# A change to a kernel

A Trainium2 kernel in Tile for eight cores. Each change is traced through the code before it is run; then its result is given, and at the end why.

## The inputs

From the reference program:

~~~python
kernel_name = 'mk_macaron_d1_jaxref_r8_01b902'
~~~

The reference program's inputs, by name, type and shape, before any split over the cores:

~~~text
L0_attn_x: bfloat16 [1, 1024, 256]
L0_attn_ln1_g: bfloat16 [256]
L0_attn_ln1_b: bfloat16 [256]
L0_attn_ln2_g: bfloat16 [256]
L0_attn_ln2_b: bfloat16 [256]
L0_attn_tm_g: bfloat16 [256]
L0_attn_tm_b: bfloat16 [256]
L0_attn_time_decay: bfloat16 [256]
L0_attn_time_first: bfloat16 [256]
L0_attn_Wk: bfloat16 [256, 256]
L0_attn_Wv: bfloat16 [256, 256]
L0_attn_Wr: bfloat16 [256, 256]
L0_attn_Wo: bfloat16 [256, 256]
L0_attn_bo: bfloat16 [256]
L0_attn_cm_g: bfloat16 [256]
L0_attn_cm_b: bfloat16 [256]
L0_attn_Wck: bfloat16 [256, 1024]
L0_attn_Wcv: bfloat16 [1024, 256]
L0_attn_Wcr: bfloat16 [256, 256]
L0_ffn_norm1_w: bfloat16 [256]
L0_ffn_norm2_w: bfloat16 [256]
L0_ffn_wq: bfloat16 [256, 2048]
L0_ffn_wk: bfloat16 [256, 512]
L0_ffn_wv: bfloat16 [256, 512]
L0_ffn_wo: bfloat16 [2048, 256]
L0_ffn_gate_w: bfloat16 [256, 8]
L0_ffn_w1: bfloat16 [8, 256, 512]
L0_ffn_w3: bfloat16 [8, 256, 512]
L0_ffn_w2: bfloat16 [8, 512, 256]
~~~

## The kernel

This version passes the check below.

~~~python
import numpy as np
from concourse import mybir, bass
import concourse.tile as tile
AF = mybir.ActivationFunctionType
OP = mybir.AluOpType
AX = mybir.AxisListType
BF = mybir.dt.bfloat16
F32 = mybir.dt.float32
F32R = mybir.dt.float32r
F16 = mybir.dt.float16
GROUPS = [list(range(8))]
ALL = ("core_a", "core_b", "hbm")
PAIR = ("core_a", "core_b")
def input_shard_spec():
    return {
        "L0_ffn_wq": (None, ALL),
        "L0_ffn_wk": (None, PAIR),
        "L0_ffn_wv": (None, PAIR),
    }
def _rope_tables():
    hd, s, theta = 128, 1024, 1000000.0
    inv = 1.0 / theta ** (np.arange(0, hd, 2, dtype=np.float32) / hd)
    ang = np.arange(s, dtype=np.float32)[None, :] * inv[:, None].astype(np.float32)
    g = float(hd) ** -0.25
    c = np.cos(ang) * g
    sn = np.sin(ang) * g
    return (
        np.concatenate([c, c], 0).astype(np.float32),
        np.concatenate([-sn, sn], 0).astype(np.float32),
    )
def _core_table():
    t = np.zeros((8, 136), np.float32)
    for r in range(8):
        t[r, :128] = 1023 - (128 * r + np.arange(128))
        if r < 7:
            t[r, 128 + r + 1] = 1.0
    return t
def kernel(tc, ins, outs):
    nc = tc.nc
    out = outs[0]
    P = "L0_ffn_"
    A = "L0_attn_"
    from contextlib import ExitStack
    with ExitStack() as es:
        W = es.enter_context(tc.sbuf_pool(name="w", bufs=1))
        T = es.enter_context(tc.sbuf_pool(name="t", bufs=2))
        PS = es.enter_context(tc.psum_pool(name="ps", bufs=2))
        def big(shape, dt=F32):
            return PS.tile(shape, dt, name="big", tag="big", bufs=2)
        def sm(shape, dt=F32, tag="ev"):
            return PS.tile(shape, dt, name=tag, tag=tag, bufs=3 if tag == "ev" else 1)
        junk = W.tile([1, 1], F32, name="junk")
        def table(func, after):
            nc.scalar.activation(junk[:], after, func)
        def warm(lhsT, rhs, n):
            wps = big([128, 512])
            for _ in range(n):
                nc.tensor.matmul(wps[:, :rhs.shape[-1]], lhsT=lhsT, rhs=rhs, start=True, stop=True)
        x8 = W.tile([128, 8, 256], BF, name="x8", tag="tok8")
        x_src = ins[A + "x"][0, :, :].rearrange("(t p) f -> p t f", p=128)
        wk = W.tile([128, 2, 128], BF, name="wk")
        wq = W.tile([128, 2, 256], BF, name="wq")
        wv = W.tile([128, 2, 128], BF, name="wv")
        row1 = W.tile([1, 256], BF, name="row1")
        ct, st = _rope_tables()
        cosT = W.tile([128, 1024], F32, name="cosT")
        sinT = W.tile([128, 1024], F32, name="sinT")
        dct = nc.inline_tensor(ct, name="cos_tab")
        dst_ = nc.inline_tensor(st, name="sin_tab")
        def cols(w):
            return w.rearrange("(k p) c -> p k c", p=128)
        nc.sync.dma_start(out=x8[:, 0:2, :], in_=x_src[:, 0:2, :])
        nc.scalar.dma_start(out=x8[:, 2:4, :], in_=x_src[:, 2:4, :])
        nc.sync.dma_start(out=x8[:, 4:6, :], in_=x_src[:, 4:6, :])
        nc.scalar.dma_start(out=row1[:], in_=ins[P + "norm1_w"][None, :])
        nc.sync.dma_start(out=x8[:, 6:8, :], in_=x_src[:, 6:8, :])
        nc.scalar.dma_start(out=wk[:], in_=cols(ins[P + "wk"]))
        nc.sync.dma_start(out=wq[:], in_=cols(ins[P + "wq"]))
        nc.scalar.dma_start(out=wv[:], in_=cols(ins[P + "wv"]))
        for hf in range(2):
            hs = slice(512 * hf, 512 * hf + 512)
            nc.sync.dma_start(out=cosT[:, hs], in_=dct[:, hs])
            nc.sync.dma_start(out=sinT[:, hs], in_=dst_[:, hs])
        x_in = W.tile([128, 256], BF, name="x_in")
        percore = W.tile([128, 136], F32, name="percore")
        wo = W.tile([128, 16, 256], BF, name="wo")
        gate_b = W.tile([128, 2, 8], BF, name="gate_b")
        w1 = [W.tile([128, 2, 512], BF, name=f"w1_{e}") for e in range(8)]
        w3 = [W.tile([128, 2, 512], BF, name=f"w3_{e}") for e in range(8)]
        w2 = [W.tile([128, 4, 256], BF, name=f"w2_{e}") for e in range(8)]
        SB = {n: W.tile([128, kt, c], BF, name=n) for n, kt, c in (("Wv", 2, 256), ("Wr", 2, 256), ("Wo", 2, 256), ("Wck", 2, 1024), ("Wcv", 8, 256), ("Wcr", 2, 256))}
        Wv, Wr, Wo, Wck, Wcv, Wcr = (SB[n] for n in ("Wv", "Wr", "Wo", "Wck", "Wcv", "Wcr"))
        BC = {n: W.tile([128, 256], BF, name="bc_" + n) for n in ("ln1_g", "ln1_b", "ln2_g", "ln2_b")}
        g1b, b1b, g2b, b2b = (BC[n] for n in ("ln1_g", "ln1_b", "ln2_g", "ln2_b"))
        bo_row = W.tile([1, 256], BF, name="bo_row")
        rows = W.tile([8, 256], BF, name="rows")
        names = [P + "norm1_w", P + "norm2_w", A + "tm_g", A + "tm_b", A + "cm_g", A + "cm_b", A + "time_decay", A + "time_first"]
        def load_expert(e):
            nc.sync.dma_start(out=w1[e][:], in_=cols(ins[P + "w1"][e]))
            nc.sync.dma_start(out=w3[e][:], in_=cols(ins[P + "w3"][e]))
            nc.sync.dma_start(out=w2[e][:], in_=cols(ins[P + "w2"][e]))
        pid = nc.sync.partition_id()
        ctab = nc.inline_tensor(_core_table(), name="core_tab")
        nc.sync.dma_start(out=x_in[:], in_=ins[A + "x"][0, bass.ds(pid * 128, 128), :])
        nc.sync.dma_start(out=wo[:], in_=cols(ins[P + "wo"]))
        load_expert(0)
        nc.sync.dma_start(out=gate_b[:], in_=cols(ins[P + "gate_w"]))
        nc.sync.dma_start(out=percore[:], in_=ctab[bass.ds(pid, 1), :].to_broadcast([128, 136]))
        for i, n in enumerate(names):
            nc.sync.dma_start(out=rows[i:i + 1, :], in_=ins[n][None, :])
        nc.sync.dma_start(out=SB["Wr"][:], in_=cols(ins[A + "Wr"]))
        for e in range(1, 8):
            load_expert(e)
        for n, t in SB.items():
            if n != "Wr":
                nc.sync.dma_start(out=t[:], in_=cols(ins[A + n]))
        for n, t in BC.items():
            nc.sync.dma_start(out=t[:], in_=ins[A + n][None, :].to_broadcast([128, 256]))
        nc.sync.dma_start(out=bo_row[:], in_=ins[A + "bo"][None, :])
        identf = W.tile([128, 128], F32, name="identf")
        nc.gpsimd.memset(identf[:], 0.0)
        nc.gpsimd.affine_select(out=identf[:], in_=identf[:], compare_op=OP.not_equal, fill=1.0, base=0, pattern=[[-1, 128]], channel_multiplier=1)
        identr = W.tile([128, 128], F32R, name="identr")
        nc.gpsimd.tensor_copy(identr[:], identf[:])
        mhalf = W.tile([128, 1], F32, name="mhalf")
        nc.gpsimd.memset(mhalf[:], -0.5)
        mone = W.tile([128, 1], F32, name="mone")
        nc.gpsimd.memset(mone[:], -1.0)
        table(AF.Exp, mhalf[0:1, 0:1])
        maskb = W.tile([128, 128], BF, name="maskb")
        nc.gpsimd.memset(maskb[:], 0.0)
        nc.gpsimd.affine_select(out=maskb[:], in_=maskb[:], compare_op=OP.is_ge, fill=-1e30, base=0, pattern=[[-1, 128]], channel_multiplier=1)
        ident = W.tile([128, 128], F16, name="ident")
        identb = W.tile([128, 128], BF, name="identb")
        nc.gpsimd.tensor_copy(ident[:], identf[:])
        nc.gpsimd.tensor_copy(identb[:], identf[:])
        halfb = W.tile([1, 128], BF, name="halfb")
        nc.gpsimd.memset(halfb[:], 0.5)
        dumb = W.tile([128, 512], F16, name="dumb")
        nc.vector.memset(dumb[:], 0.0)
        vvs = W.tile([128, 8, 130], F16, name="vv")
        nc.gpsimd.memset(vvs[:, :, 128:130], 1.0)
        def two(tag, shape, dt):
            return [W.tile(shape, dt, name=f"{tag}{i}") for i in range(2)]
        warm(dumb[:, 0:128], dumb[:, 0:256], 15)
        def swapped(dst, src, heads, eng):
            d = dst[:].rearrange("p k (h two c) -> p (k h) two c", h=heads, two=2)
            q = src[:].rearrange("p k (h two c) -> p (k h) two c", h=heads, two=2)
            eng(d[:, :, 0, :], q[:, :, 1, :])
            eng(d[:, :, 1, :], q[:, :, 0, :])
        wkf = W.tile([128, 2, 128], F32R, name="wkf")
        wkrf = W.tile([128, 2, 128], F32R, name="wkrf")
        wqf = W.tile([128, 2, 256], F32R, name="wqf")
        wqrf = W.tile([128, 2, 256], F32R, name="wqrf")
        wvf = W.tile([128, 2, 128], F32R, name="wvf")
        nc.scalar.copy(wkf[:], wk[:])
        swapped(wkrf, wk, 1, nc.scalar.copy)
        wqr = W.tile([128, 2, 256], BF, name="wqr")
        wkr = W.tile([128, 2, 128], BF, name="wkr")
        wts = [(wqf, wqrf, wkf, wkrf, wvf), (wq, wqr, wk, wkr, wv)]
        row1f = W.tile([1, 256], F32, name="row1f")
        nc.scalar.copy(row1f[:], row1[:])
        v1ps = sm([128, 2])
        for k in range(2):
            nc.tensor.transpose(v1ps[:, k:k + 1], row1f[:, k * 128:(k + 1) * 128], identf[0:1, 0:1])
        vec1 = W.tile([128, 2], F32, name="vec1")
        nc.vector.tensor_copy(vec1[:], v1ps[:])
        vec = W.tile([128, 2, 8], F32, name="vec")
        N1, N2, TG, TB, CG, CB, TD, TF = range(8)
        gate_f = W.tile([128, 2, 8], F32, name="gate_f")
        omtf = W.tile([128, 2], F32, name="omtf")
        Wra = W.tile([128, 2, 256], F16, name="Wra")
        Wrb = W.tile([128, 2, 256], F16, name="Wrb")
        decT = W.tile([128, 2, 128], F32, name="decT")
        sel = percore[:, 128:136]
        def v(i, k):
            return vec[:, k, i:i + 1]
        def late_setup():
            rows_f = W.tile([8, 256], F32, name="rows_f")
            nc.gpsimd.tensor_copy(rows_f[:], rows[:])
            vps = sm([128, 2, 8])
            for k in range(2):
                nc.tensor.transpose(vps[:, k, :], rows_f[:, k * 128:(k + 1) * 128], identf[0:8, 0:8])
            nc.vector.tensor_copy(vec[:], vps[:])
            for k in range(2):
                nc.scalar.activation(decT[:, k, :], percore[:, 0:128], AF.Exp, scale=v(TD, k))
                nc.gpsimd.tensor_scalar(out=gate_f[:, k, :], in0=gate_b[:, k, :], scalar1=v(N2, k), scalar2=None, op0=OP.mult)
        cos16 = W.tile([128, 1024], F16, name="cos16")
        sin16 = W.tile([128, 1024], F16, name="sin16")
        def later_setup(marker):
            nc.gpsimd.tensor_copy(wqr[0:1, :, 0:1], marker)
            nc.gpsimd.tensor_copy(wkr[0:1, :, 0:1], marker)
            swapped(wqr, wq, 2, nc.gpsimd.tensor_copy)
            swapped(wkr, wk, 1, nc.gpsimd.tensor_copy)
            for t, f in ((cos16, cosT), (sin16, sinT)):
                nc.gpsimd.tensor_copy(t[0:1, 0:2], marker[:, :, 0])
                nc.gpsimd.tensor_copy(t[:], f[:])
            for t in (Wra, Wrb):
                nc.gpsimd.tensor_copy(t[0:1, :, 0:1], marker)
            nc.gpsimd.tensor_scalar(out=omtf[:], in0=vec[:, :, TF], scalar1=-1.0, scalar2=1.0, op0=OP.mult, op1=OP.add)
            for k in range(2):
                nc.gpsimd.tensor_scalar(out=Wra[:, k, :], in0=Wr[:, k, :], scalar1=v(TF, k), scalar2=None, op0=OP.mult)
                nc.gpsimd.tensor_scalar(out=Wrb[:, k, :], in0=Wr[:, k, :], scalar1=omtf[:, k:k + 1], scalar2=None, op0=OP.mult)
        def rpow(dst, src):
            return nc.gpsimd.tensor_tensor(out=dst, in0=src, in1=mhalf[:].to_broadcast(list(src.shape)), op=OP.pow)
        def stats(src):
            s6 = T.tile([128, 6], F32, name="s6")
            nc.vector.bn_stats(s6[:], src)
            mv = T.tile([128, 2], F32, name="mv")
            nc.vector.bn_aggr(mv[:], s6[:])
            return mv
        def rstd(var, mul, add):
            e = T.tile([128, 1], F32, name="rs_e")
            nc.vector.tensor_scalar(out=e[:], in0=var, scalar1=mul, scalar2=add, op0=OP.mult, op1=OP.add)
            r = T.tile([128, 1], F32, name="rs_r", bufs=4)
            rpow(r[:], e[:])
            return r
        def norm_to(dst, src, mv, r):
            nc.vector.tensor_scalar(out=dst, in0=src, scalar1=mv[:, 0:1], scalar2=r[:], op0=OP.subtract, op1=OP.mult)
        IDS = {F32: identf, F32R: identr, F16: ident}
        def transpose2(src, dt):
            res = []
            for k in range(2):
                ps = sm([128, 128], dt, tag=("ev", "sH")[k])
                nc.tensor.transpose(ps[:], src[:, k * 128:(k + 1) * 128], IDS[dt][:])
                res.append(ps)
            return res
        def warm_after(mm, n):
            with tc.issue_after(mm.ins):
                warm(dumb[:, 0:128], dumb[:], n)
        def gather(dst, src):
            with tc.collective(replica_groups=GROUPS, shared_outs=[dst], sems=1) as cc:
                inc = cc.remote_dma_broadcast_einops(dst, src, remote_sem=cc.sems[0], repeat="R p f -> S p R f")
                cc.wait_inc(cc.sems[0], inc, acquire=[dst])
        def alltoall(dst, src):
            with tc.collective(replica_groups=GROUPS, shared_outs=[dst], sems=1) as cc:
                inc = cc.remote_dma_broadcast_einops(dst, src, remote_sem=cc.sems[0], rearrange="R p (S f) -> S p R f")
                cc.wait_inc(cc.sems[0], inc, acquire=[dst])
        norm_done = [None]
        def local_norm(xall):
            xn8s = [W.tile([128, 4, 256], F32R, name=f"xn8_{c}", tag=f"qT{c}") for c in range(2)]
            mv8 = W.tile([128, 8, 2], F32, name="mv8")
            rs, normed, pows = [], [None], []
            for c in range(2):
                cs = slice(4 * c, 4 * c + 4)
                for t in range(4 * c, 4 * c + 4):
                    s6 = T.tile([128, 6], F32, name="s68", bufs=4)
                    nc.vector.bn_stats(s6[:], x8[:, t, :])
                    nc.vector.bn_aggr(mv8[:, t, :], s6[:])
                e = T.tile([128, 4], F32, name="ln_e")
                nc.vector.tensor_scalar(out=e[:], in0=mv8[:, cs, 1], scalar1=1.0 + 1e-5, scalar2=1e-10, op0=OP.mult, op1=OP.add)
                r = T.tile([128, 4], F32, name="ln_r")
                last_pow = rpow(r[:], e[:])
                rs.append(r)
                pows.append(last_pow)
            with tc.issue_after(last_pow.ins):
                nc.gpsimd.tensor_copy(wvf[:], wv[:])
                swapped(wqrf, wq, 2, nc.gpsimd.tensor_copy)
            nc.vector.tensor_copy(wqf[:], wq[:])
            for c in range(2):
                cs = slice(4 * c, 4 * c + 4)
                r = rs[c]
                nb = T.tile([128, 4], F32, name="ln_nb")
                with tc.issue_after(normed[0].ins if c else pows[0].ins):
                    nc.vector.scalar_tensor_tensor(out=nb[:], in0=mv8[:, cs, 0], scalar=-1.0, in1=r[:], op0=OP.mult, op1=OP.mult)
                for i in range(4):
                    t = 4 * c + i
                    if i == 1 or c and i == 3:
                        nc.scalar.activation(xn8s[c][:, i, :], x8[:, t, :], AF.Identity, scale=r[:, i:i + 1], bias=nb[:, i:i + 1])
                    else:
                        normed[0] = nc.vector.tensor_scalar(out=xn8s[c][:, i, :], in0=x8[:, t, :], scalar1=r[:, i:i + 1], scalar2=nb[:, i:i + 1], op0=OP.mult, op1=OP.add)
                pts = [sm([128, 4, 128], F32R) if c else sm([128, 4, 128], F32R, tag=("ev", "sH")[k]) for k in range(2)]
                for i in range(4):
                    for k in range(2):
                        nc.tensor.transpose(pts[k][:, i, :], xn8s[c][:, i, 128 * k:128 * k + 128], identr[:])
                norm_done[0] = nc.vector.tensor_scalar(out=xall[:, cs, 0:128], in0=pts[0][:], scalar1=vec1[:, 0:1], scalar2=None, op0=OP.mult)
                nc.scalar.activation(xall[:, cs, 128:256], pts[1][:], AF.Copy, scale=vec1[:, 1:2])
        def ffn(xs, s):
            XD = F32R if s == 0 else F16
            xall = W.tile([128, 8, 256], XD, name=f"xall{s}", tag="xall")
            if s == 0:
                local_norm(xall)
            else:
                mv = stats(xs)
                r_n = rstd(mv[:, 1:2], 1.0 + 1e-5, 1e-10)
                xn = T.tile([128, 256], XD, name=f"xn{s}", bufs=1)
                norm_to(xn[:], xs, mv, r_n)
                ps = transpose2(xn[:], XD)
                xnT = W.tile([128, 256], XD, name=f"xnT{s}", tag="xnT")
                nc.vector.tensor_scalar(out=xnT[:, 0:128], in0=ps[0][:], scalar1=vec1[:, 0:1], scalar2=None, op0=OP.mult)
                nc.scalar.activation(xnT[:, 128:256], ps[1][:], AF.Copy, scale=vec1[:, 1:2])
                gather(xall[:], xnT[:])
                warm(xnT[:, 0:128], xnT[:], 9)
            h0 = W.tile([128, 256], F32, name=f"h0{s}", tag="h0")
            def residual():
                m = stats(xs) if s == 0 else mv
                norm_to(h0[:], xs, m, rstd(m[:, 1:2], 1.0, 1e-5))
            if s:
                residual()
            wq, wqr, wk, wkr, wv = wts[s]
            xk = [xall[:, :, k * 128:(k + 1) * 128] for k in range(2)]
            kT = W.tile([128, 1024], XD, name=f"kT{s}", tag="kT")
            qT = [W.tile([128, 1024], XD, name=f"qT{s}_{h}", tag=f"qT{h}") for h in range(2)]
            MD = F32 if s == 0 else F16
            cT, sT = (cosT, sinT) if s == 0 else (cos16, sin16)
            def proj(w, wr, dst, c, mode):
                pa, pb = sm([128, 512])[:], big([128, 512])[:]
                for pp, ww in ((pa, w), (pb, wr)):
                    for k in range(2):
                        nc.tensor.matmul(pp, lhsT=ww[k], rhs=xk[k][:, 4 * c:4 * c + 4, :], start=(k == 0), stop=(k == 1))
                cs = slice(512 * c, 512 * c + 512)
                m1 = T.tile([128, 512], MD, name=f"m1{s}", tag="m1")
                m2 = T.tile([128, 512], MD, name=f"m2{s}", tag="m2")
                nc.vector.tensor_mul(m1[:], pa, cT[:, cs])
                if mode == "act":
                    pbs = T.tile([128, 512], MD, name=f"pbs{s}", tag="pbs", bufs=2)
                    nc.scalar.copy(pbs[:], pb)
                    nc.vector.tensor_mul(m2[:], pbs[:], sT[:, cs])
                elif mode in ("pool1", "pool2"):
                    pbs = T.tile([128, 512], MD, name=f"pbs{s}", tag="pbs", bufs=2)
                    nc.scalar.copy(pbs[:], pb)
                    nc.gpsimd.tensor_mul(m2[:], pbs[:], sT[:, cs])
                else:
                    nc.vector.tensor_mul(m2[:], pb, sT[:, cs])
                (nc.vector if mode in ("dve", "act", "pool1") else nc.gpsimd).tensor_add(dst[:, cs], m1[:], m2[:])
            def proj_k(c, mode):
                proj([wk[:, k, :] for k in range(2)], [wkr[:, k, :] for k in range(2)], kT, c, mode)
            def proj_q(h, c, mode):
                hs = slice(128 * h, 128 * h + 128)
                proj([wq[:, k, hs] for k in range(2)], [wqr[:, k, hs] for k in range(2)], qT[h], c, mode)
            def proj_v(c):
                pv = sm([128, 4, 128])
                for j in range(4):
                    for k in range(2):
                        nc.tensor.matmul(pv[:, j, :], lhsT=xk[k][:, 4 * c + j, :], rhs=wv[:, k, :], start=(k == 0), stop=(k == 1))
                nc.scalar.copy(vvs[:, 4 * c:4 * c + 4, 0:128], pv[:])
            osb = [W.tile([128, 8, 128], F16, name=f"osb{s}_{h}", tag=f"osb{h}") for h in range(2)]
            def scores(h, qt):
                nk = qt + 1
                ss = big([128, 1024]) if qt >= 4 else sm([128, 512], tag="sH")
                for c0 in range(0, nk, 4):
                    c1 = min(nk, c0 + 4)
                    last = c1 == nk
                    nc.tensor.matmul(ss[:, c0 * 128:c1 * 128], lhsT=qT[h][:, qt * 128:qt * 128 + 128], rhs=kT[:, c0 * 128:c1 * 128], start=True, stop=not last)
                    if last:
                        nc.tensor.matmul(ss[:, qt * 128:nk * 128], lhsT=identb[:], rhs=maskb[:], start=False, stop=True)
                nm = T.tile([128, 1], F32, name="nm", bufs=4)
                last_max[0] = nc.vector.tensor_reduce(nm[:], ss[:, :nk * 128], axis=AX.X, op=OP.max, negate=True)
                p = T.tile([128, 1024], F16, name="p", bufs=4)
                nc.scalar.activation(p[:, :nk * 128], ss[:, :nk * 128], AF.Exp, bias=nm[:])
                return p
            def flip(h, qt, p):
                nk = qt + 1
                pt = sm([128, 8, 128], F16)
                for j in range(nk):
                    nc.tensor.transpose(pt[:, j, :], p[:, j * 128:j * 128 + 128], ident[:])
                pTs = T.tile([128, 8, 128], F16, name="pTs", bufs=3)
                (nc.scalar.copy if qt in (2, 3, 4) else nc.vector.tensor_copy)(pTs[:, :nk, :], pt[:, :nk, :])
                return pTs
            last_pv = [None]
            last_max = [None]
            def values(h, qt, pTs):
                nk = qt + 1
                po = sm([128, 129])
                for j in range(nk):
                    last_pv[0] = nc.tensor.matmul(po[:], lhsT=pTs[:, j, :], rhs=vvs[:, j, 0:129], start=(j == 0), stop=(j == nk - 1))
                return po
            def collect(po):
                ou = T.tile([128, 129], F32, name="ou", bufs=4)
                nc.scalar.copy(ou[:], po[:])
                return ou
            def normalise(h, qt, ou, eng):
                rd = T.tile([128, 1], F32, name="rd", bufs=4)
                if eng is nc.vector:
                    nc.vector.reciprocal(rd[:], ou[:, 128:129])
                    nc.vector.tensor_scalar(out=osb[h][:, qt, :], in0=ou[:, 0:128], scalar1=rd[:], scalar2=None, op0=OP.mult)
                else:
                    nc.gpsimd.tensor_tensor(out=rd[:], in0=ou[:, 128:129], in1=mone[:], op=OP.pow)
                    nc.gpsimd.tensor_mul(osb[h][:, qt, :], ou[:, 0:128], rd[:].to_broadcast([128, 128]))
            oall = [W.tile([128, 8, 128], F16, name=f"oall{s}_{h}", tag=f"oall{h}") for h in range(2)]
            oaTs = [W.tile([128, 8, 128], F16, name=f"oaT{s}_{h}", tag=f"oaT{h}") for h in range(2)]
            def flip_out(h):
                for g in range(2):
                    pt = sm([128, 4, 128], F16, tag=("ev", "sH")[g])
                    for j in range(4):
                        nc.tensor.transpose(pt[:, j, :], oall[h][:, 4 * g + j, :], ident[:])
                    (nc.vector.tensor_copy if g == 0 else nc.scalar.copy)(oaTs[h][:, 4 * g:4 * g + 4, :], pt[:])
            def add_out(h, dst):
                for r in range(8):
                    nc.tensor.matmul(dst, lhsT=oaTs[h][:, r, :], rhs=wo[:, 2 * r + h, :], start=False, stop=(h == 1 and r == 7))
            units = [(0, qt) for qt in (0, 1, 4, 2, 5, 3, 6)] + [(1, 3), (0, 7)] + [(1, qt) for qt in (2, 7, 1, 6, 0, 5, 4)]
            proj_k(0, "dve" if s == 0 else "act")
            proj_q(0, 0, "pool" if s == 0 else "act")
            proj_v(0)
            proj_k(1, "dve" if s == 0 else "act")
            proj_q(0, 1, "pool1" if s == 0 else "act")
            early = [scores(*units[0]), scores(*units[1])]
            proj_v(1)
            NU = len(units)
            pp_, pT_, po_, ou_ = {}, {}, {}, {}
            E = mybir.EngineType
            for _ in range(1):
                for i in range(-3, NU + 2):
                    if i in (-1, 0):
                        proj_q(1, i + 1, "pool2")
                    if i == 5 and s == 0:
                        late_setup()
                        with tc.issue_after(last_max[0].ins):
                            residual()
                    if 0 <= i - 1 < NU:
                        ou_[i - 1] = collect(po_[i - 1]) if i - 1 < NU - 3 else po_[i - 1]
                    if i + 3 < NU:
                        pp_[i + 3] = early[i + 3] if i < -1 else scores(*units[i + 3])
                    if 0 <= i - 2 < NU:
                        normalise(*units[i - 2], ou_[i - 2], nc.gpsimd if i - 2 < NU - 3 else nc.vector)
                    if 0 <= i + 1 < NU:
                        pT_[i + 1] = flip(*units[i + 1], pp_[i + 1])
                    if 0 <= i < NU:
                        po_[i] = values(*units[i], pT_[i])
                    if i == 10:
                        alltoall(oall[0][:], osb[0][:].rearrange("p a b -> p (a b)"))
            alltoall(oall[1][:], osb[1][:].rearrange("p a b -> p (a b)"))
            table(AF.Silu, osb[1][0:1, 0, 0:1])
            with tc.issue_after(last_pv[0].ins):
                flip_out(0)
                hps = sm([128, 257])
                nc.tensor.matmul(hps[:, 0:256], lhsT=identf[:], rhs=h0[:], start=True, stop=False)
            add_out(0, hps[:, 0:256])
            flip_out(1)
            add_out(1, hps[:, 0:256])
            nc.vector.memset(hps[:, 256:257], (256 * 1e-5) ** 0.5)
            warm(oaTs[1][:, 7, :], dumb[:], 4)
            hh = W.tile([128, 256], F32, name=f"hh{s}", tag="hh")
            sq = T.tile([128, 257], F32, name="sq", bufs=1)
            ms = T.tile([128, 1], F32, name="ms")
            nc.scalar.activation(sq[:], hps[:], AF.Square, scale=1.0 / 16, accum_out=ms[:])
            nc.scalar.copy(hh[:], hps[:, 0:256])
            r2 = T.tile([128, 1], F32, name="r2")
            rpow(r2[:], ms[:])
            pg2 = sm([128, 2, 128])
            for k in range(2):
                nc.tensor.transpose(pg2[:, k, :], hh[:, k * 128:(k + 1) * 128], identf[:])
            hhT = T.tile([128, 2, 128], F32, name="hhT", bufs=1)
            nc.scalar.copy(hhT[:], pg2[:])
            h2 = T.tile([128, 256], F16, name="h2", bufs=1)
            nc.vector.tensor_scalar(out=h2[:], in0=hh[:], scalar1=r2[:], scalar2=None, op0=OP.mult)
            ps = transpose2(h2[:], F16)
            h2b = T.tile([128, 2, 128], F16, name="h2b", bufs=1)
            nc.vector.tensor_scalar(out=h2b[:, 0, :], in0=ps[0][:], scalar1=v(N2, 0), scalar2=None, op0=OP.mult)
            nc.scalar.activation(h2b[:, 1, :], ps[1][:], AF.Copy, scale=v(N2, 1))
            pg = sm([128, 8])
            for k in range(2):
                nc.tensor.matmul(pg[:], lhsT=hhT[:, k, :], rhs=gate_f[:, k, :], start=(k == 0), stop=(k == 1))
            lg = T.tile([128, 8], F32, name="lg")
            nc.vector.tensor_scalar(out=lg[:], in0=pg[:], scalar1=r2[:], scalar2=None, op0=OP.mult)
            m8 = T.tile([128, 8], F32, name="m8")
            nc.vector.max(m8[:], lg[:])
            dd = T.tile([128, 1], F32, name="dd")
            nc.vector.tensor_sub(dd[:], m8[:, 0:1], m8[:, 1:2])
            th = T.tile([128, 1], F32, name="th")
            nc.scalar.activation(th[:], dd[:], AF.Tanh, scale=0.5)
            ga = T.tile([128, 2], F32, name="ga")
            nc.vector.tensor_scalar(out=ga[:, 0:1], in0=th[:], scalar1=-0.25, scalar2=0.25, op0=OP.mult, op1=OP.add)
            nc.vector.tensor_scalar(out=ga[:, 1:2], in0=th[:], scalar1=0.5, scalar2=None, op0=OP.mult)
            wA = T.tile([128, 8], F32, name="wA")
            nc.vector.tensor_scalar(out=wA[:], in0=lg[:], scalar1=m8[:, 1:2], scalar2=ga[:, 0:1], op0=OP.is_ge, op1=OP.mult)
            wB = T.tile([128, 8], F32, name="wB")
            nc.vector.tensor_scalar(out=wB[:], in0=lg[:], scalar1=m8[:, 0:1], scalar2=ga[:, 1:2], op0=OP.is_ge, op1=OP.mult)
            ww = T.tile([128, 8], F32, name="ww")
            nc.vector.tensor_add(ww[:], wA[:], wB[:])
            acc = W.tile([128, 256], F32, name=f"acc{s}", tag="acc")
            nc.vector.scalar_tensor_tensor(out=acc[:], in0=hh[:], scalar=0.5, in1=xs, op0=OP.mult, op1=OP.add)
            res = acc
            def up(e, f0, nf):
                p1 = sm([128, nf, 128], tag=("sH", "ev")[(e + f0 // 2) % 2])
                p3 = sm([128, nf, 128])
                for pp, wx in ((p1, w1[e]), (p3, w3[e])):
                    for f in range(nf):
                        fs = slice((f0 + f) * 128, (f0 + f) * 128 + 128)
                        for k in range(2):
                            nc.tensor.matmul(pp[:, f, :], lhsT=wx[:, k, fs], rhs=h2b[:, k, :], start=(k == 0), stop=(k == 1))
                si = T.tile([128, nf, 128], F16, name="si", tag=f"si{nf}")
                nc.scalar.activation(si[:], p1[:], AF.Silu)
                gg = T.tile([128, nf, 128], F16, name="gg", tag=f"gg{nf}")
                nc.vector.tensor_mul(gg[:], si[:], p3[:])
                return si, gg
            def up_all(e):
                return [(f0, nf, *up(e, f0, nf)) for f0, nf in (((0, 2), (2, 2)) if e == 7 else ((0, 4),))]
            gs = {0: up_all(0)}
            for e in range(8):
                if e < 7:
                    gs[e + 1] = up_all(e + 1)
                if s == 0 and e == 1:
                    later_setup(gs[1][0][3][0:1, 0:2, 0:1])
                py = big([128, 256])
                for f0, nf, _, gg in gs[e]:
                    for f in range(nf):
                        last_w2 = nc.tensor.matmul(py[:], lhsT=gg[:, f, :], rhs=w2[e][:, f0 + f, :], start=(f0 + f == 0), stop=(f0 + f == 3))
                if e == 7 and s == 1:
                    res = W.tile([128, 256], BF, name="fin")
                nc.vector.scalar_tensor_tensor(out=res[:], in0=py[:], scalar=ww[:, e:e + 1], in1=acc[:], op0=OP.mult, op1=OP.add)
            if s == 0:
                table(AF.Exp, gs[7][1][2][0:1, 0, 0:1])
                warm_after(last_w2, 9)
            return res
        def send_halo(dst, src):
            nc.vector.tensor_mul(dst, src[:, None, :].to_broadcast([128, 8, 2]), sel[:, :, None].to_broadcast([128, 8, 2]))
        def recv_sum(dst, src):
            with nc.allow_low_precision("at most one nonzero term"):
                nc.vector.tensor_reduce(dst, src.rearrange("p r c -> p c r"), axis=AX.X, op=OP.add)
        def two_ln(src, g, b, rs_add, name):
            mv = stats(src)
            ra = rstd(mv[:, 1:2], 1.0, rs_add)
            t = T.tile([128, 256], F32, name="tl_t", bufs=1)
            nc.vector.scalar_tensor_tensor(out=t[:], in0=src, scalar=mv[:, 0:1], in1=g, op0=OP.subtract, op1=OP.mult)
            u = T.tile([128, 256], F32, name="tl_u", bufs=1)
            nc.vector.scalar_tensor_tensor(out=u[:], in0=t[:], scalar=ra[:], in1=b, op0=OP.mult, op1=OP.add)
            mv2 = stats(u[:])
            rb = rstd(mv2[:, 1:2], 1.0, 1e-12)
            n = T.tile([128, 256], F16, name="tl_n", bufs=1)
            norm_to(n[:], u[:], mv2, rb)
            return n, mv
        def affine_T(dst, n, gi, bi):
            ps = transpose2(n[:], F16)
            nc.vector.tensor_scalar(out=dst[:, 0, 1:129], in0=ps[0][:], scalar1=v(gi, 0), scalar2=v(bi, 0), op0=OP.mult, op1=OP.add)
            nc.scalar.activation(dst[:, 1, 1:129], ps[1][:], AF.Identity, scale=v(gi, 1), bias=v(bi, 1))
        xa = ffn(x_in[:], 0)
        n2, mv = two_ln(xa[:], g1b[:], b1b[:], 1e-17, "a")
        xlnT = W.tile([128, 2, 130], F16, name="xlnT")
        affine_T(xlnT, n2, TG, TB)
        pay = W.tile([128, 8, 4], F32, name="pay")
        send_halo(pay[:, :, 2:4], xlnT[:, :, 128])
        vm = T.tile([128, 2], F32, name="vm")
        for hh in range(2):
            pvv = sm([128, 128], tag="ev")
            for k in range(2):
                nc.tensor.matmul(pvv[:], lhsT=Wv[:, k, hh * 128:hh * 128 + 128], rhs=xlnT[:, k, 1:129], start=(k == 0), stop=(k == 1))
            sq = T.tile([128, 128], F32, name="sqv")
            nc.vector.tensor_tensor_reduce(out=sq[:], in0=pvv[:], in1=decT[:, hh, :], scale=1.0, scalar=0.0, op0=OP.mult, op1=OP.add, accum_out=vm[:, hh:hh + 1])
        nc.vector.tensor_copy(pay[:, :, 0:2], vm[:, None, :].to_broadcast([128, 8, 2]))
        dpay = W.tile([128, 8, 4], F32, name="dpay")
        alltoall(dpay[:], pay[:].rearrange("p a b -> p (a b)"))
        rz = rstd(mv[:, 1:2], 1.0, 1e-5)
        z = W.tile([128, 256], F32, name="z")
        norm_to(z[:], xa[:], mv, rz)
        pr = sm([128, 256], tag="sH")
        for k in range(2):
            nc.tensor.matmul(pr[:], lhsT=xlnT[:, k, 1:129], rhs=Wra[:, k, :], start=(k == 0), stop=False)
        pc = sm([128, 256])
        nc.tensor.matmul(pc[:], lhsT=halfb[:], rhs=bo_row[:], start=True, stop=False)
        recv_sum(xlnT[:, :, 0], dpay[:, :, 2:4])
        vms = T.tile([128, 2], F32, name="vms")
        recv_sum(vms[:], dpay[:, :, 0:2])
        vmb = W.tile([128, 2, 128], F16, name="vmb")
        nc.vector.tensor_scalar(out=vmb[:], in0=vms[:, :, None].to_broadcast([128, 2, 128]), scalar1=0.5, scalar2=None, op0=OP.mult)
        for k in range(2):
            nc.tensor.matmul(pr[:], lhsT=xlnT[:, k, 0:128], rhs=Wrb[:, k, :], start=False, stop=(k == 1))
        thr = T.tile([128, 256], F32, name="thr", bufs=1)
        nc.scalar.activation(thr[:], pr[:], AF.Tanh, scale=0.5)
        for k in range(2):
            mm = nc.tensor.matmul(pc[:], lhsT=vmb[:, k, :], rhs=Wo[:, k, :], start=False, stop=(k == 1))
        warm_after(mm, 12)
        tm = T.tile([128, 256], F32, name="tm", bufs=1)
        nc.vector.scalar_tensor_tensor(out=tm[:], in0=thr[:], scalar=1.0, in1=pc[:], op0=OP.add, op1=OP.mult)
        x2 = W.tile([128, 256], F32, name="x2")
        nc.vector.tensor_add(x2[:], tm[:], z[:])
        base = W.tile([128, 256], F32, name="base")
        nc.gpsimd.tensor_add(base[:], x2[:], xa[:])
        n4, _ = two_ln(x2[:], g2b[:], b2b[:], 1e-12, "b")
        xcT = W.tile([128, 2, 130], F16, name="xcT")
        affine_T(xcT, n4, CG, CB)
        pay2 = W.tile([128, 8, 2], F16, name="pay2")
        send_halo(pay2[:], xcT[:, :, 128])
        dpay2 = W.tile([128, 8, 2], F16, name="dpay2")
        alltoall(dpay2[:], pay2[:].rearrange("p a b -> p (a b)"))
        kr = W.tile([128, 8, 128], F16, name="kr")
        kc = W.tile([128, 8, 128], F16, name="kc")
        for hf in range(2):
            pk = sm([128, 4, 128], tag=("ev", "sH")[hf])
            for f in range(4):
                for k in range(2):
                    c0 = (4 * hf + f) * 128
                    nc.tensor.matmul(pk[:, f, 1:128], lhsT=Wck[:, k, c0:c0 + 128], rhs=xcT[:, k, 1:128], start=(k == 0), stop=(k == 1))
            fs = slice(4 * hf, 4 * hf + 4)
            nc.scalar.activation(kr[:, fs, 1:128], pk[:, :, 1:128], AF.Relu, scale=1.0 / 16)
            nc.vector.tensor_mul(kc[:, fs, 1:128], kr[:, fs, 1:128], kr[:, fs, 1:128])
        prc = sm([128, 256])
        for k in range(2):
            nc.tensor.matmul(prc[:], lhsT=xcT[:, k, 1:129], rhs=Wcr[:, k, :], start=(k == 0), stop=(k == 1))
        thc = T.tile([128, 256], F32, name="thc", bufs=1)
        nc.scalar.activation(thc[:], prc[:], AF.Tanh, scale=0.5)
        recv_sum(xcT[:, :, 0], dpay2[:])
        pk0 = sm([128, 8, 1])
        for f in range(8):
            for k in range(2):
                nc.tensor.matmul(pk0[:, f, :], lhsT=Wck[:, k, f * 128:f * 128 + 128], rhs=xcT[:, k, 0:1], start=(k == 0), stop=(k == 1))
        kr0 = T.tile([128, 8, 1], F16, name="kr0")
        nc.scalar.activation(kr0[:], pk0[:], AF.Relu, scale=1.0 / 16)
        nc.vector.tensor_mul(kc[:, :, 0:1], kr0[:], kr0[:])
        pvc = sm([128, 256])
        for f in range(8):
            mm = nc.tensor.matmul(pvc[:], lhsT=kc[:, f, :], rhs=Wcv[:, f, :], start=(f == 0), stop=(f == 7))
        warm_after(mm, 6)
        u = T.tile([128, 256], F32, name="u", bufs=1)
        nc.vector.scalar_tensor_tensor(out=u[:], in0=thc[:], scalar=1.0, in1=pvc[:], op0=OP.add, op1=OP.mult)
        xb = W.tile([128, 256], F32, name="xb")
        nc.vector.scalar_tensor_tensor(out=xb[:], in0=u[:], scalar=128.0, in1=base[:], op0=OP.mult, op1=OP.add)
        fin = ffn(xb[:], 1)
        fall = W.tile([128, 8, 256], BF, name="fall", tag="tok8")
        for hf, eng in ((0, nc.sync), (1, nc.scalar)):
            rs = slice(64 * hf, 64 * hf + 64)
            gather(fall[rs], fin[rs])
            eng.dma_start(out=out[0, :, :].rearrange("(r p) f -> p r f", p=128)[rs], in_=fall[rs])
~~~

## The check

Each version is built for the chip and then run in the instruction-level simulator with its race detector on. The run must end, and the outputs must be finite and agree with the reference within bounds. A version can fail by a data race, a semaphore race, a deadlock, NaN or inf, wrong values, a read of memory that it has not written, or a refusal by the build. The simulator fills memory that was never written with NaN and refuses most reads of bytes that still belong to an earlier tile. Tile gives a tile its slot at its first write; tiles of one tag take their slots in the order in which the code first writes them, while other ready work may be reordered; a deadlock over slots is found when the kernel is built.

## Change 1, to the kernel above

~~~diff
--- before.py
+++ after.py
@@ -182,6 +182,7 @@
             for k in range(2):
                 nc.tensor.transpose(vps[:, k, :], rows_f[:, k * 128:(k + 1) * 128], identf[0:8, 0:8])
             nc.vector.tensor_copy(vec[:], vps[:])
+            nc.gpsimd.tensor_scalar(out=vec[:, :, CG:CB + 1], in0=vec[:, :, CG:CB + 1], scalar1=1.0 / 16, scalar2=None, op0=OP.mult)
             for k in range(2):
                 nc.scalar.activation(decT[:, k, :], percore[:, 0:128], AF.Exp, scale=v(TD, k))
                 nc.gpsimd.tensor_scalar(out=gate_f[:, k, :], in0=gate_b[:, k, :], scalar1=v(N2, k), scalar2=None, op0=OP.mult)
@@ -290,7 +291,7 @@
                 nc.vector.tensor_scalar(out=xnT[:, 0:128], in0=ps[0][:], scalar1=vec1[:, 0:1], scalar2=None, op0=OP.mult)
                 nc.scalar.activation(xnT[:, 128:256], ps[1][:], AF.Copy, scale=vec1[:, 1:2])
                 gather(xall[:], xnT[:])
-                warm(xnT[:, 0:128], xnT[:], 9)
+                warm(xnT[:, 0:128], xnT[:], 15)
             h0 = W.tile([128, 256], F32, name=f"h0{s}", tag="h0")
             def residual():
                 m = stats(xs) if s == 0 else mv
@@ -401,8 +402,8 @@
             E = mybir.EngineType
             for _ in range(1):
                 for i in range(-3, NU + 2):
-                    if i in (-1, 0):
-                        proj_q(1, i + 1, "pool2")
+                    if i in (0, 2):
+                        proj_q(1, i // 2, "pool2")
                     if i == 5 and s == 0:
                         late_setup()
                         with tc.issue_after(last_max[0].ins):
@@ -501,7 +502,7 @@
                 nc.vector.scalar_tensor_tensor(out=res[:], in0=py[:], scalar=ww[:, e:e + 1], in1=acc[:], op0=OP.mult, op1=OP.add)
             if s == 0:
                 table(AF.Exp, gs[7][1][2][0:1, 0, 0:1])
-                warm_after(last_w2, 9)
+                warm_after(last_w2, 15)
             return res
         def send_halo(dst, src):
             nc.vector.tensor_mul(dst, src[:, None, :].to_broadcast([128, 8, 2]), sel[:, :, None].to_broadcast([128, 8, 2]))
@@ -545,9 +546,10 @@
         norm_to(z[:], xa[:], mv, rz)
         pr = sm([128, 256], tag="sH")
         for k in range(2):
-            nc.tensor.matmul(pr[:], lhsT=xlnT[:, k, 1:129], rhs=Wra[:, k, :], start=(k == 0), stop=False)
+            mm = nc.tensor.matmul(pr[:], lhsT=xlnT[:, k, 1:129], rhs=Wra[:, k, :], start=(k == 0), stop=False)
         pc = sm([128, 256])
         nc.tensor.matmul(pc[:], lhsT=halfb[:], rhs=bo_row[:], start=True, stop=False)
+        warm_after(mm, 4)
         recv_sum(xlnT[:, :, 0], dpay[:, :, 2:4])
         vms = T.tile([128, 2], F32, name="vms")
         recv_sum(vms[:], dpay[:, :, 0:2])
@@ -559,7 +561,7 @@
         nc.scalar.activation(thr[:], pr[:], AF.Tanh, scale=0.5)
         for k in range(2):
             mm = nc.tensor.matmul(pc[:], lhsT=vmb[:, k, :], rhs=Wo[:, k, :], start=False, stop=(k == 1))
-        warm_after(mm, 12)
+        warm_after(mm, 16)
         tm = T.tile([128, 256], F32, name="tm", bufs=1)
         nc.vector.scalar_tensor_tensor(out=tm[:], in0=thr[:], scalar=1.0, in1=pc[:], op0=OP.add, op1=OP.mult)
         x2 = W.tile([128, 256], F32, name="x2")
@@ -573,8 +575,9 @@
         send_halo(pay2[:], xcT[:, :, 128])
         dpay2 = W.tile([128, 8, 2], F16, name="dpay2")
         alltoall(dpay2[:], pay2[:].rearrange("p a b -> p (a b)"))
-        kr = W.tile([128, 8, 128], F16, name="kr")
         kc = W.tile([128, 8, 128], F16, name="kc")
+        def relu_sq(dst, src):
+            nc.vector.scalar_tensor_tensor(out=dst, in0=src, scalar=0.0, in1=src, op0=OP.max, op1=OP.mult)
         for hf in range(2):
             pk = sm([128, 4, 128], tag=("ev", "sH")[hf])
             for f in range(4):
@@ -582,32 +585,32 @@
                     c0 = (4 * hf + f) * 128
                     nc.tensor.matmul(pk[:, f, 1:128], lhsT=Wck[:, k, c0:c0 + 128], rhs=xcT[:, k, 1:128], start=(k == 0), stop=(k == 1))
             fs = slice(4 * hf, 4 * hf + 4)
-            nc.scalar.activation(kr[:, fs, 1:128], pk[:, :, 1:128], AF.Relu, scale=1.0 / 16)
-            nc.vector.tensor_mul(kc[:, fs, 1:128], kr[:, fs, 1:128], kr[:, fs, 1:128])
+            relu_sq(kc[:, fs, 1:128], pk[:, :, 1:128])
         prc = sm([128, 256])
         for k in range(2):
             nc.tensor.matmul(prc[:], lhsT=xcT[:, k, 1:129], rhs=Wcr[:, k, :], start=(k == 0), stop=(k == 1))
         thc = T.tile([128, 256], F32, name="thc", bufs=1)
-        nc.scalar.activation(thc[:], prc[:], AF.Tanh, scale=0.5)
+        nc.scalar.activation(thc[:], prc[:], AF.Tanh, scale=8.0)
         recv_sum(xcT[:, :, 0], dpay2[:])
         pk0 = sm([128, 8, 1])
         for f in range(8):
             for k in range(2):
                 nc.tensor.matmul(pk0[:, f, :], lhsT=Wck[:, k, f * 128:f * 128 + 128], rhs=xcT[:, k, 0:1], start=(k == 0), stop=(k == 1))
-        kr0 = T.tile([128, 8, 1], F16, name="kr0")
-        nc.scalar.activation(kr0[:], pk0[:], AF.Relu, scale=1.0 / 16)
-        nc.vector.tensor_mul(kc[:, :, 0:1], kr0[:], kr0[:])
+        relu_sq(kc[:, :, 0:1], pk0[:])
         pvc = sm([128, 256])
         for f in range(8):
             mm = nc.tensor.matmul(pvc[:], lhsT=kc[:, f, :], rhs=Wcv[:, f, :], start=(f == 0), stop=(f == 7))
-        warm_after(mm, 6)
+        warm_after(mm, 10)
         u = T.tile([128, 256], F32, name="u", bufs=1)
         nc.vector.scalar_tensor_tensor(out=u[:], in0=thc[:], scalar=1.0, in1=pvc[:], op0=OP.add, op1=OP.mult)
         xb = W.tile([128, 256], F32, name="xb")
         nc.vector.scalar_tensor_tensor(out=xb[:], in0=u[:], scalar=128.0, in1=base[:], op0=OP.mult, op1=OP.add)
         fin = ffn(xb[:], 1)
         fall = W.tile([128, 8, 256], BF, name="fall", tag="tok8")
-        for hf, eng in ((0, nc.sync), (1, nc.scalar)):
-            rs = slice(64 * hf, 64 * hf + 64)
-            gather(fall[rs], fin[rs])
+        halves = [slice(0, 64), slice(64, 128)]
+        with tc.collective(replica_groups=GROUPS, shared_outs=[fall[:]], sems=2) as cc:
+            incs = [cc.remote_dma_broadcast_einops(fall[rs], fin[rs], remote_sem=cc.sems[i], repeat="R p f -> S p R f") for i, rs in enumerate(halves)]
+            for i, rs in enumerate(halves):
+                cc.wait_inc(cc.sems[i], incs[i], acquire=[fall[rs]])
+        for rs, eng in zip(halves, (nc.sync, nc.scalar)):
             eng.dma_start(out=out[0, :, :].rearrange("(r p) f -> p r f", p=128)[rs], in_=fall[rs])
~~~

### Trace

1. Diff, in order.
 - `late_setup`: a GpSimd multiply of `vec[:, :, CG:CB + 1]` (columns 4 and 5) by 1/16, in place in SBUF.
 - `ffn`, s=1: `warm` goes from 9 to 15 matmuls into one `big` tile.
 - Attention loop: `proj_q(1, 0/1)` moves from trips i = -1, 0 to i = 0, 2; tags `ev` and `big`.
 - End of `ffn` 0: `warm_after` goes from 9 to 15.
 - Time mix: `mm` names the Wra matmul; a new `warm_after(mm, 4)` takes a `big` tile. The later one goes from 12 to 16.
 - Channel mix: `kr` and `kr0` go; `relu_sq` on VectorE reads `pk` (tags `ev`, `sH`) and `pk0` (`ev`) and writes `kc`. Tanh scale goes from 0.5 to 8.0, `warm_after` from 6 to 10.
 - End: two gathers become one collective with two semaphores; the two output DMAs follow it.

2. Scaling of `vec`. The indices are N1=0, N2=1, TG=2, TB=3, CG=4, CB=5, TD=6, TF=7, so 4:6 covers exactly CG and CB. The write follows `nc.vector.tensor_copy(vec[:], vps[:])`, which fills all 8 columns; Tile orders this write-then-update across engines. The operand is SBUF, legal for GpSimd. Neighbours read TD and N2, which are other columns. `late_setup` runs only under `i == 5 and s == 0`, so the scale is applied once. The only reader of CG and CB is `affine_T(xcT, n4, CG, CB)`, far later. Could a second use be mis-scaled? `ffn` 1 reads only N2 and `vec1`, so none is.

3. Arithmetic of the scale. `xcT` is now 1/16 of its old value, the halo column included, because `send_halo` copies `xcT[:, :, 128]`. Then `pk` is 1/16 of the old one, and max(pk,0)*pk should equal the old relu(pk/16)^2. `prc` is 1/16 as well, and 8.0 * prc equals 0.5 * 16 * prc. The factor 128.0 at `xb` stays right. F16 values near 1/16 stay normal. The algebra is consistent.

4. Moved `proj_q`. Does a score read `qT[1]` before it is written? `units[7]` is (1, 3), scored at i=4, reading columns 384:512 of `qT[1]`, half c=0, written at i=0. `units[9]` is (1, 2), scored at i=6, also c=0. `units[10]` is (1, 7), scored at i=7, reading 896:1024, half c=1, written at i=2. Every write precedes its read, and the later units come after both.

5. Slots for the move. `ev` has three slots. At i=2 the sequence is po_0, pt for unit 2, po_1, then `pa`. `pa` takes po_0's slot, freed by `collect` at i=1. `pt` for unit 3 takes the slot of the former `pt`, copied at i=1. po_2 takes po_1's slot, collected at i=2 before `values`. For `big` at i=2, units 2 (qt 4) and 4 (qt 5) were scored at i=-1 and i=1; `pb` takes unit 2's slot, whose reduce and Exp are already written. The Exp, flip and copies wait on nothing later. At i=0 the pattern is the old one. No cycle forms.

6. Longer warms. Each `warm` writes one `big` tile with start=True, and `dumb` and `xnT` are already written. `warm_after(mm, 4)` sits while `pr` (tag `sH`) and `pc` (tag `ev`) are open groups. Does its start=True clear their written bits? The Trainium skill's PSUM page limits that clearing to the bank holding the output, and `big` owns other banks (4 of 8; `ev` 3, `sH` 1). The open sums survive. Both `big` slots are free of pending readers there, since the `py` tiles were read by the combine ops.

7. `relu_sq`. The line is `nc.vector.scalar_tensor_tensor(out=dst, in0=src, scalar=0.0, in1=src, op0=OP.max, op1=OP.mult)`. First call: src is `pk[:, :, 1:128]`, from `sm([128, 4, 128], tag="ev")`, so a PSUM tile. Second: the same under `sH`. Third: `pk0[:]`, again PSUM. Thus in0 and in1 are both tensor inputs from PSUM, in all three calls. Does sharing one address make it legal? The Trainium skill's PSUM page says a VectorE instruction may take at most one tensor input from PSUM, and that given two, the chip reads the second as zeros without an error; its exceptions are pointer scalars and the match pairs, not a repeated operand. Here `scalar=0.0` is the only non-tensor. The removed code kept to the rule: ScalarE evacuated `pk` to `kr` in SBUF and VectorE squared that. Elsewhere each VectorE op with PSUM has one such input: `tensor_mul(gg, si, p3)`, the combine with `py` and `acc`, `tensor_mul(m1, pa, cT)`. So the operand pair is one the hardware rules do not allow.

8. Consequence of step 7. If the build checks operands, it refuses all three instructions. If not, and the run follows the silicon, `kc` is max(pk,0)*0 = 0, `pvc` is 0, and the channel-mix term of `xb` vanishes: finite wrong values. If the simulator reads both inputs normally, the value is right. The printed lines do not settle which.

9. Remaining accesses of `kc`. Columns 1:128 and column 0 are both written before `pvc`, so removing `kr` leaves no unwritten byte. Shapes [128, 4, 127] and [128, 8, 1] match.

10. Final collective. Two broadcasts write disjoint partitions 0:64 and 64:128 of `fall`, each with its own semaphore, `cc.sems[0]` and `cc.sems[1]`, each waited with its own `incs[i]`. No wait can be met by the other's increment. `shared_outs=[fall[:]]` covers both, and `acquire=[fall[rs]]` covers what each output DMA reads. `fin` is complete before either send by dependency. This closes on the separate semaphores.

11. Weighing. Ordering, slots, scaling and the collective hold. The one fault is the pair of PSUM inputs in `relu_sq`, present on every schedule and visible when the instruction is built. A refusal would come first; zeroed channel mix is the next possibility. The forecast is that the build rejects the operands.

Verdict before the run: the build refuses it (chance of passing: 30 in 100).

### Result

The version was refused by the build.

~~~text
AssertionError: scalar_tensor_tensor: in0 and in1 cannot both be in PSUM; an instruction reads at most one non-scalar input from PSUM (copy one to SBUF first)
~~~

## Trying a fix

Step 7 found this fault. The message's in0 and in1 are the two `src` operands of the `scalar_tensor_tensor` in `relu_sq`, PSUM views of `pk` or `pk0` in all three calls. Copying in1 to SBUF inside the helper mends every call and keeps the fused operation.

~~~diff
--- before.py
+++ after.py
@@ -578,5 +578,7 @@
         kc = W.tile([128, 8, 128], F16, name="kc")
         def relu_sq(dst, src):
-            nc.vector.scalar_tensor_tensor(out=dst, in0=src, scalar=0.0, in1=src, op0=OP.max, op1=OP.mult)
+            ev = T.tile(list(src.shape), F16, name="rsq")
+            nc.scalar.copy(ev[:], src)
+            nc.vector.scalar_tensor_tensor(out=dst, in0=src, scalar=0.0, in1=ev[:], op0=OP.max, op1=OP.mult)
         for hf in range(2):
             pk = sm([128, 4, 128], tag=("ev", "sH")[hf])
~~~

Each call now has one PSUM input, and max(src, 0) times the F16 copy gives the square with rounding like that of the former `kr`. The two `rsq` slots take 2 × 1016 bytes per partition before padding, against 2048 for the removed `kr`; the third call reuses the first slot after its reader. The remaining risk is a fault hidden behind the refusal, in the moved `proj_q` or the merged final collective, and both recount cleanly. Chance of passing: 84 in 100.

The patched version passed the check.

The run confirms that the patch cures the fault for the check; the patched version was not run on a chip. One input is now an SBUF copy and the fused VectorE operation stays. Given up is a part of the change: a ScalarE evacuation returns in each of the three calls, and VectorE waits for it. The run shows no fault in the moved `proj_q` or the merged collective, but no run tested either alone.

## Why change 1 failed

The deciding rule is that a VectorE instruction, the match pairs apart, may read at most one non-scalar input from PSUM. The build asserts it, and the Trainium skill's PSUM page gives the same limit for VectorE. It counts operands, not distinct addresses. Before the change, ScalarE wrote `kr` and `kr0` to SBUF, and `tensor_mul` read only those.

On a chip. The build refuses this version, so no program exists and nothing reaches a chip.

The trace in hindsight. The forecast was right. Step 7 decided it, by tracing both inputs to PSUM tiles and refusing the excuse of a shared address.

Step 5 is likely false in "`pb` takes unit 2's slot". The order under `big` is unit 2 at i=-1, `pb` at i=0, unit 4 at i=1, `pb` at i=2. With two slots the last likely takes the slot of the `pb` of i=0, which `nc.scalar.copy(pbs[:], pb)` has read. Its "At i=0 the pattern is the old one" holds only for the writes inside that trip: formerly a `proj_q` at i=-1 preceded it, and now none does, so the `ev` tiles before its `pa` differ. The finding of no cycle still holds: the patched version, with these lines unchanged, was built and passed.

Step 8 left open whether the build checks the operands; it does. Its zero-result branch was not run.

To carry over. When a change gives a VectorE instruction an input from PSUM, as a fused evacuation and product does here, trace every tensor input to its pool: two PSUM inputs are refused, even when both name the same tile.
